# A change to a kernel

A Trainium2 kernel in raw Bass. Each change is traced through the code before it is run; then its result is given, and at the end why.

## The inputs

From the reference program:

~~~python
kernel_name = 'mk_macaron_d1_jaxref_r8_20af90'
~~~

The reference program's inputs, by name, type and shape:

~~~text
L0_attn_x: float32 [8, 256, 128]
L0_attn_Wq: float32 [128, 128]
L0_attn_Wk: float32 [128, 128]
L0_attn_Wv: float32 [256, 128]
L0_attn_Wg: float32 [256, 128]
L0_attn_Wo: float32 [128, 256]
L0_attn_gnorm_w: float32 [64]
L0_ffn_w_red: float32 [128, 16]
L0_ffn_wg: float32 [8, 16]
L0_ffn_w1: float32 [8, 128, 512]
L0_ffn_b1: float32 [8, 512]
L0_ffn_w2: float32 [8, 512, 128]
L0_ffn_b2: float32 [8, 128]
~~~

## The kernel

This version passes the check below. Parts that the changes do not touch are left out, as marked.

~~~python
from contextlib import ExitStack
import numpy as np
import concourse.bass as bass
from concourse import mybir
F32 = mybir.dt.float32
F16 = mybir.dt.float16
I32 = mybir.dt.int32
U32 = mybir.dt.uint32
ALU = mybir.AluOpType
ACT = mybir.ActivationFunctionType
AX = mybir.AxisListType
P = 128
SEQS, T, D = 8, 256, 128
TOKENS = SEQS * T
NT = TOKENS // P
TPS = T // P
E, F, GATE = 8, 512, 16
NF = F // P
NS = (TOKENS + E * (P - 1)) // P
HEADS, DK, DV = 4, 32, 64
VD = HEADS * DV
EPS = 1e-5
ROW_SCALE = 16.0
WEIGHT_SCALE = 64.0
UNSCALE = 1.0 / (ROW_SCALE * WEIGHT_SCALE)
RSQRT_MAGIC = float(0x5F3759DF)
NEWTON_STEPS = 3
C_THRESH = 0
C_IOTA_E = C_THRESH + NT
C_IOTA_S = C_IOTA_E + E
C_BEFORE = C_IOTA_S + NS
C_TOKEN = C_BEFORE + E * E
C_COLS = C_TOKEN + NT
def rope_tables():
    inv_freq = (1.0 / np.float32(10000.0) ** (np.arange(0, DK, 2, dtype=np.float32) / np.float32(DK))).astype(np.float32)
    angle = (np.arange(T, dtype=np.float32)[:, None] * inv_freq[None, :]).astype(np.float64)
    cos = np.tile(np.cos(angle).T, (2 * HEADS, 1))
    sin = np.tile(np.concatenate([-np.sin(angle).T, np.sin(angle).T]), (HEADS, 1))
    gamma = 1.0 - 2.0 ** (-5.0 - np.arange(HEADS))
    grow = np.repeat(gamma[:, None] ** np.arange(T)[None, :], DK, axis=0)
    q_factor = grow * DK ** -0.5 * UNSCALE
    k_factor = UNSCALE / grow
    table = np.stack([cos * q_factor, cos * k_factor, sin * q_factor, sin * k_factor], axis=1)
    return np.ascontiguousarray(table.reshape(P, 4 * T).astype(np.float32))
def small_constants():
    table = np.zeros((P, C_COLS), np.float32)
    table[:, C_THRESH:C_IOTA_E] = P * np.arange(NT)
    table[:, C_IOTA_E:C_IOTA_S] = np.arange(E)
    table[:, C_IOTA_S:C_BEFORE] = np.arange(NS)
    e = np.arange(E)
    table[:, C_BEFORE:C_TOKEN] = (e[None, :] < e[:, None]).astype(np.float32).reshape(-1)
    table[:, C_TOKEN:] = P * np.arange(NT)[None, :] + np.arange(P)[:, None]
    return table
def half_constants():
    i = np.arange(P)
    tile, expert = i // E, i % E
    parts = [
        i[:, None] == i[None, :],
        i[:, None] < i[None, :],
        (expert[:, None] == expert[None, :]) & (tile[:, None] < tile[None, :]),
        np.tile(i, (P, 1)),
        np.ones((P, P)),
        expert[:, None] == np.arange(E)[None, :],
    ]
    return np.concatenate([np.asarray(p, np.float16) for p in parts], axis=1)
def causal_mask():
    i = np.arange(P)
    causal = (i[:, None] <= i[None, :]).astype(np.float32)
    return np.concatenate([np.eye(P, dtype=np.float32), causal, np.ones((P, P), np.float32), causal,
                           (i[:, None] // DV == np.arange(P // DV)[None, :]).astype(np.float32)], axis=1)
class Counter:
    def __init__(self, engine, sem, step=1):
        self.engine, self.sem, self.step, self.count = engine, sem, step, 0
    def mark(self, instruction):
        instruction.then_inc(self.sem, self.step)
        self.count += self.step
        return (self.sem, self.count)
    def wait(self, *marks):
        for m in marks:
            if m is not None:
                self.engine.wait_ge(*m)
def macaron(nc, x, w_proj, w_o, gnorm, w_redT, wg, w1, b1T, w2, b2, rope, consts, halves, masks, out):
    ctx = ExitStack()
    with ctx:
        ctx.enter_context(nc.allow_low_precision("float16 parts are exact splits"))
        def sb(name, shape, dt=F32):
            return ctx.enter_context(nc.sbuf_tensor(name, shape, dt))
        def ring(name, n, shape, dt=F32):
            return [sb(f"{name}{i}", shape, dt) for i in range(n)]
        def sem(name):
            return ctx.enter_context(nc.semaphore(name))
        def dma_counters(name, n):
            return [Counter(None, sem(f"{name}{i}"), 16) for i in range(n)]
# ... lines 94 to 97 left out
        sp = nc.sync
        banks = [ctx.enter_context(nc.psum_tensor(f"bank{i}", [P, 512], F32)) for i in range(8)]
        emptied = [None] * 8
        c32 = sb("c32", [P, C_COLS])
        c16 = sb("c16", [P, 5 * P + E], F16)
        mask_sb = sb("mask_sb", [P, 4 * P + 2])
        rope_sb = sb("rope_sb", [P, 4 * T])
        ident16, before16, tile_before16, iota16, ones16 = (c16[:, k * P:(k + 1) * P] for k in range(5))
        expert16 = c16[:, 5 * P:5 * P + E]
        ident32, score_mask, head_rows = mask_sb[:, 0:P], mask_sb[:, P:4 * P], mask_sb[:, 4 * P:]
        x_sb = sb("x_sb", [P, NT, D])
        row_stats = sb("row_stats", [P, NT, 6])
        row_mean_var = sb("row_mean_var", [P, NT, 2])
        xnT = sb("xnT", [P, 2, TOKENS], F16)
        w_proj32 = sb("w_proj32", [P, 4 * P + 2 * VD])
        w_proj16 = sb("w_proj16", [P, 2, 4 * P + 2 * VD], F16)
# ... lines 114 to 117 left out
        w_stage = sb("w_stage", [P, 2, E * F])
        w1_16 = sb("w1_16", [P, E * NF * 2 * P], F16)
        w2_16 = sb("w2_16", [P, E * NF * 2 * D], F16)
        b1_sb = sb("b1_sb", [P, E * NF])
        b2_sb = sb("b2_sb", [P, E * D])
        rows_dram = [nc.dram_tensor(f"rows{k}", [TOKENS, 2 * D], F16) for k in range(2)]
        y_dram = [nc.dram_tensor(f"y{k}", [NS * P, D], F32) for k in range(2)]
        def load(name, dst, src):
            return Counter(None, sem(f"load_{name}"), 16).mark(sp.dma_start(dst, src))
        LOADS = 2
        x_tiles = x.rearrange("(t p) d -> p t d", p=P)
        x_in = []
        for g in range(LOADS):
            n = NT // LOADS
            x_in.append(load(f"x{g}", x_sb[:, g * n:(g + 1) * n, :], x_tiles[:, g * n:(g + 1) * n, :]))
            if g == 0:
                wg_in = load("wg", wg_sb[:, :], wg)
                w_redT_in = load("w_redT", w_redT_sb[:, :], w_redT)
                masks_in = load("masks", mask_sb[:, :], masks)
                halves_in = load("halves", c16[:, :], halves)
        W_PARTS = 4
        ep = E // W_PARTS
        w1_in, w2_in = [], []
        for g in range(W_PARTS):
            cols = slice(g * ep * F, (g + 1) * ep * F)
            w1_in.append(load(f"w1_{g}", w_stage[:, 0, cols].rearrange("p (e f) -> p e f", e=ep),
                              w1[g * ep:(g + 1) * ep].rearrange("e d f -> d e f")))
        consts_in = load("consts", c32[:, :], consts)
        b1_in = load("b1", b1_sb[:, :], b1T)
        for g in range(W_PARTS):
            cols = slice(g * ep * F, (g + 1) * ep * F)
# ... lines 149 to 181 left out
        COL_GATE = NT // LOADS
        def gate_norms():
            ones = dve.mark(dve.engine.memset(rs_val[:, :], 1.0))
            dve.wait(wg_in)
            m = dve.mark(dve.engine.tensor_tensor(gate_sq[:, :], wg_sb[:, :], wg_sb[:, :], ALU.mult))
            dve.wait(m)
            m = dve.mark(dve.engine.tensor_reduce(gate_ss[:, :], gate_sq[:, :], AX.X, ALU.add))
            dve.wait(m, ones)
            return dve.mark(dve.engine.tensor_scalar(rs_val[0:E, COL_GATE:COL_GATE + 1], gate_ss[:, :], 1e-8, None, ALU.max))
        def gate_weights(rs_ready):
# ... lines 192 to 206 left out
            m = act.mark(act.engine.activation(gate_w16[:, 0, :], gate_w32[:, :], ACT.Copy))
            pool.wait(m)
            return pool.mark(pool.engine.tensor_tensor(gate_w16[:, 1, :], gate_w32[:, :], gate_w16[:, 0, :], ALU.subtract)), scaled
        def weights_hi(hi, src, loaded):
            act.wait(loaded)
            scaled = act.mark(act.engine.activation(src, src, ACT.Copy, scale=WEIGHT_SCALE))
            act.wait(scaled)
            return act.mark(act.engine.activation(hi, src, ACT.Copy))
        def weights_lo(lo, src, hi, hi_ready):
            pool.wait(hi_ready)
            return pool.mark(pool.engine.tensor_tensor(lo, src, hi, ALU.subtract))
        def expert_weights_views(w16, which, g):
            src = w_stage[:, which, g * ep * F:(g + 1) * ep * F].rearrange("p (m c) -> p m c", c=P)
            dst = w16[:, g * ep * 2 * F:(g + 1) * ep * 2 * F].rearrange("p (m h c) -> p m h c", h=2, c=P)
            return src, dst[:, :, 0, :], dst[:, :, 1, :]
        def expert_weights_hi(w16, which, g, loaded):
            src, hi, lo = expert_weights_views(w16, which, g)
            return weights_hi(hi, src, loaded)
        def expert_weights_lo(w16, which, g, hi_ready):
            src, hi, lo = expert_weights_views(w16, which, g)
            return weights_lo(lo, src, hi, hi_ready)
        def split_expert_weights(w16, which, g, loaded):
            return expert_weights_lo(w16, which, g, expert_weights_hi(w16, which, g, loaded))
        def layernorm_stats(tiles, ready):
            marks = []
            for t, m in zip(tiles, ready):
                dve.wait(m)
                marks.append(dve.mark(dve.engine.bn_stats(row_stats[:, t, :], x_sb[:, t, :])))
            for t, m in zip(tiles, marks):
                dve.wait(m)
                m = dve.mark(dve.engine.bn_aggr(row_mean_var[:, t, :], row_stats[:, t, :]))
            return m
        def layernorm_value(col, t0, n, stats_ready, val_read):
            k = ROW_SCALE ** -2
            dve.wait(stats_ready, val_read)
            return dve.mark(dve.engine.tensor_scalar(rs_val[:, col:col + n], row_mean_var[:, t0:t0 + n, 1],
                                                     k, EPS * k, ALU.mult, ALU.add))
        ROW_BUFS = SEQS
# ... lines 245 to 249 left out
        xn16_stored = [None] * ROW_BUFS
        def normalise(seq, buf, col, rs_ready):
            n32 = xn32[buf]
            dve.wait(rs_ready, xn32_read[buf])
            for j in range(TPS):
                t = TPS * seq + j
                m = dve.mark(dve.engine.tensor_scalar(n32[:, j, :], x_sb[:, t, :], row_mean_var[:, t, 0:1],
                                                      rs_out[:, col + j:col + j + 1], ALU.subtract, ALU.mult))
            return m
        def rows_hi(buf, normalised):
            act.wait(normalised, xn16_transposed[buf], xn16_stored[buf])
            return act.mark(act.engine.activation(xn16[buf][:, :, 0, :], xn32[buf][:, :, :], ACT.Copy))
        def rows_lo(buf, hi, lo_engine):
            n32, n16 = xn32[buf], xn16[buf]
            lo_engine.wait(hi)
            lo = lo_engine.mark(lo_engine.engine.tensor_tensor(n16[:, :, 1, :], n32[:, :, :], n16[:, :, 0, :], ALU.subtract))
            xn32_read[buf] = lo
            return lo
        def store_rows(k, seq, buf, split):
            sp.wait_ge(*split)
            rows = rows_dram[k].ap().rearrange("(t p) c -> p t c", p=P)[:, TPS * seq:TPS * (seq + 1), :]
            xn16_stored[buf] = rows_store[buf].mark(
                sp.dma_start(rows, xn16[buf][:, :, :, :].rearrange("p t h d -> p t (h d)")))
            return xn16_stored[buf]
        xnT_read = [None] * SEQS
        def transpose_rows(seq, buf, split, b):
            n16 = xn16[buf]
            b16 = banks[b][:, :].bitcast(F16)
# ... lines 278 to 283 left out
            xn16_transposed[buf] = m
            act.wait(m, xnT_read[seq])
            m = act.mark(act.engine.activation(xnT[:, :, seq * T:(seq + 1) * T],
                                               b16[:, 0:2 * T].rearrange("p (h t) -> p h t", h=2), ACT.Copy))
            emptied[b] = m
            return m
        logits = sb("logits", [P, NT, E])
        def gate_matmuls(seq, xT_ready, w_ready, b):
            def product(j, rows, weights, first, last):
                if j == 0 and first:
                    pe.wait(xT_ready, w_ready, emptied[b])
                t = TPS * seq + j
                m = pe.engine.matmul(banks[b][:, j * E:(j + 1) * E], xnT[:, rows, t * P:(t + 1) * P], gate_w16[:, weights, :],
                                     start=first, stop=last)
                if j == TPS - 1 and last:
                    xnT_read[seq] = pe.mark(m)
            return [lambda j=j, a=a: product(j, *a) for j in range(TPS)
                    for a in ((0, 0, True, False), (0, 1, False, False), (1, 0, False, True))]
        def gate_logits(seq, b):
            act.wait(xnT_read[seq])
            m = act.mark(act.engine.activation(logits[:, TPS * seq:TPS * (seq + 1), :],
                                               banks[b][:, 0:TPS * E].rearrange("p (t e) -> p t e", e=E),
                                               ACT.Copy, scale=UNSCALE))
            emptied[b] = m
            return m
        shape_te = [P, NT, E]
        r_max = sb("r_max", [P, NT])
        r_shift = sb("r_shift", shape_te)
        r_exp = sb("r_exp", shape_te)
        r_sum = sb("r_sum", [P, NT])
        half_score = [sb(f"half_score{k}", [P, NT]) for k in range(2)]
        r_cand = sb("r_cand", shape_te)
        r_expert = sb("r_expert", [P, NT])
        member = sb("member", shape_te, F16)
        count16 = sb("count16", [P, P], F16)
        r_rank = sb("r_rank", shape_te)
        r_total = sb("r_total", [P, E])
        r_cmp = sb("r_cmp", [P, E, NT])
        r_tiles = sb("r_tiles", [P, E])
        r_tri = sb("r_tri", [P, E, E])
        r_start = sb("r_start", [P, E])
        r_start_slot = sb("r_start_slot", [P, E])
        r_posf = sb("r_posf", [P, NT])
        slot_of = [sb(f"slot_of{k}", [P, NT], U32) for k in range(2)]
        r_posi = sb("r_posi", [P, NT], I32)
        r_rowi = sb("r_rowi", [P, NT], I32)
        r_tilei = sb("r_tilei", [P, NT], I32)
        r_rowf = sb("r_rowf", [P, NT])
        r_tilef = sb("r_tilef", [P, NT])
        row_hot = sb("row_hot", [P, NT, P], F16)
        tile_hot = sb("tile_hot", [P, NT, NS])
        tile_token = sb("tile_token", [P, NT, NS], F16)
        token_of = [sb(f"token_of{k}", [P, NS], U32) for k in range(2)]
        s_cmp = sb("s_cmp", [1, NS, E - 1])
        s_expert = sb("s_expert", [1, NS])
        offsets = [sb(f"offsets{k}", [1, 3, NS], I32) for k in range(2)]
        OFF_W, OFF_B1, OFF_B2 = range(3)
        def route(k, logits_ready):
            v = dve.engine
            def step(instruction):
                m = dve.mark(instruction)
                dve.wait(m)
                return m
            def over_experts(a):
                return a.unsqueeze(2).broadcast_to(shape_te)
            dve.wait(logits_ready, consts_in)
            step(v.tensor_reduce(r_max[:, :], logits[:, :, :], AX.X, ALU.max))
            shifted = step(v.tensor_tensor(r_shift[:, :, :], logits[:, :, :], over_experts(r_max[:, :]), ALU.subtract))
            act.wait(shifted)
            exps = act.mark(act.engine.activation(r_exp[:, :, :], r_shift[:, :, :], ACT.Exp))
            iota_e = c32[:, C_IOTA_E:C_IOTA_S].unsqueeze(1).broadcast_to(shape_te)
            step(v.tensor_scalar(r_cand[:, :, :], r_shift[:, :, :], 0.0, float(E), ALU.is_lt, ALU.mult))
            step(v.tensor_tensor(r_cand[:, :, :], r_cand[:, :, :], iota_e, ALU.add))
            step(v.tensor_reduce(r_expert[:, :], r_cand[:, :, :], AX.X, ALU.min))
            m = step(v.tensor_tensor(member[:, :, :], iota_e, over_experts(r_expert[:, :]), ALU.is_equal))
            members = member[:, :, :].rearrange("p t e -> p (t e)")
            counts, ranks, tokens = banks[0], banks[1], banks[2]
            pe.wait(m, emptied[0])
            m = pe.mark(pe.engine.matmul(counts[:, 0:P], members, ones16, start=True, stop=True))
            dve.wait(m)
            m = dve.mark(v.tensor_copy(count16[:, :], counts[:, 0:P]))
            emptied[0] = m
            pe.wait(m, emptied[1])
            pe.engine.matmul(ranks[:, P:P + E], count16[:, :], expert16, start=True, stop=True)
            pe.engine.matmul(ranks[:, 0:P], before16, members, start=True, stop=False)
            ranked = pe.mark(pe.engine.matmul(ranks[:, 0:P], count16[:, :], tile_before16, start=False, stop=True))
            dve.wait(ranked)
            step(v.tensor_copy(r_total[:, :], ranks[:, P:P + E]))
            thresholds = c32[:, C_THRESH:C_IOTA_E].unsqueeze(1).broadcast_to([P, E, NT])
            step(v.tensor_tensor(r_cmp[:, :, :], r_total[:, :].unsqueeze(2).broadcast_to([P, E, NT]), thresholds, ALU.is_gt))
            step(v.tensor_reduce(r_tiles[:, :], r_cmp[:, :, :], AX.X, ALU.add))
            before = c32[:, C_BEFORE:C_TOKEN].rearrange("p (a b) -> p a b", a=E)
            step(v.tensor_tensor(r_tri[:, :, :], r_tiles[:, :].unsqueeze(1).broadcast_to([P, E, E]), before, ALU.mult))
            started = step(v.tensor_reduce(r_start[:, :], r_tri[:, :, :], AX.X, ALU.add))
            step(v.tensor_scalar(r_start_slot[:, :], r_start[:, :], float(P), None, ALU.mult))
            m = step(v.tensor_tensor(r_rank[:, :, :], ranks[:, 0:P].rearrange("p (t e) -> p t e", e=E),
                                     r_start_slot[:, :].unsqueeze(1).broadcast_to(shape_te), ALU.add))
            emptied[1] = m
            step(v.tensor_tensor(r_rank[:, :, :], r_rank[:, :, :], member[:, :, :], ALU.mult))
            step(v.tensor_reduce(r_posf[:, :], r_rank[:, :, :], AX.X, ALU.add))
            step(v.tensor_copy(r_posi[:, :], r_posf[:, :]))
            dve.mark(v.tensor_scalar(r_rowi[:, :], r_posi[:, :], P - 1, None, ALU.bitwise_and))
            split_pos = dve.mark(v.tensor_scalar(r_tilei[:, :], r_posi[:, :], 7, None, ALU.logical_shift_right))
            iota_s = c32[0:1, C_IOTA_S:C_BEFORE].unsqueeze(2).broadcast_to([1, NS, E - 1])
            starts = r_start[0:1, 1:E].unsqueeze(1).broadcast_to([1, NS, E - 1])
            dve.wait(started)
            compared = dve.mark(v.tensor_tensor(s_cmp[:, :, :], starts, iota_s, ALU.is_le))
            dve.wait(split_pos)
            dve.mark(v.tensor_copy(r_rowf[:, :], r_rowi[:, :]))
            located = dve.mark(v.tensor_copy(r_tilef[:, :], r_tilei[:, :]))
            dve.wait(compared)
            experts_known = dve.mark(v.tensor_reduce(s_expert[:, :], s_cmp[:, :, :], AX.X, ALU.add))
            shape_ts = [P, NT, NS]
            iota_ts = c32[:, C_IOTA_S:C_BEFORE].unsqueeze(1).broadcast_to(shape_ts)
            dve.wait(located)
            hot = dve.mark(v.tensor_tensor(tile_hot[:, :, :], iota_ts, r_tilef[:, :].unsqueeze(2).broadcast_to(shape_ts), ALU.is_equal))
            dve.wait(experts_known)
            for row, unit in ((OFF_W, 2 * F), (OFF_B1, NF), (OFF_B2, D)):
                offsets_ready = dve.mark(v.tensor_scalar(offsets[k][:, row, :], s_expert[:, :], float(unit), None, ALU.mult))
            dve.wait(hot)
            dve.mark(v.tensor_tensor(tile_token[:, :, :], tile_hot[:, :, :],
                                     c32[:, C_TOKEN:C_COLS].unsqueeze(2).broadcast_to(shape_ts), ALU.mult))
            pe.wait(emptied[2])
            for t in range(NT):
                m = dve.mark(v.tensor_scalar(row_hot[:, t, :], iota16, r_rowf[:, t:t + 1], None, ALU.is_equal))
                pe.wait(m)
                m = pe.engine.matmul(tokens[:, 0:NS], row_hot[:, t, :], tile_token[:, t, :], start=(t == 0), stop=(t == NT - 1))
            m = pe.mark(m)
            slots_ready = dve.mark(v.tensor_copy(slot_of[k][:, :], r_posf[:, :]))
            dve.wait(m)
            tokens_ready = dve.mark(v.tensor_copy(token_of[k][:, :], tokens[:, 0:NS]))
            emptied[2] = tokens_ready
            dve.wait(exps)
            step(v.tensor_reduce(r_sum[:, :], r_exp[:, :, :], AX.X, ALU.add))
            step(v.reciprocal(half_score[k][:, :], r_sum[:, :]))
            scores_ready = dve.mark(v.tensor_scalar(half_score[k][:, :], half_score[k][:, :], 0.5, None, ALU.mult))
            return slots_ready, scores_ready, tokens_ready, offsets_ready
        GATHERS, SLOTS_T, HIDDEN, RESULTS = 8, 3, 3, 4
        slot_rows = ring("slot_rows", GATHERS, [P, 2, D], F16)
        gather_done = dma_counters("gathered", GATHERS)
        slotT = ring("slotT", SLOTS_T, [P, 2, P], F16)
        hidden32 = ring("hidden32_", HIDDEN, [P, NF, P])
        hidden16 = ring("hidden16_", HIDDEN, [P, 2, NF, P], F16)
        y_sb = ring("y_sb", RESULTS, [P, D])
        y_store = dma_counters("y_stored", RESULTS)
        BANK_T, BANK_UP, BANK_DOWN = (0, 1, 7), (2, 3, 4), (5, 6)
        gathered, transposed, t_copied, up_done, activated, hidden_split, down_done, y_stored = ({} for _ in range(8))
        def load_offsets(eng, k, row, limit, ready):
            regs = [eng.engine.alloc_register(f"off{k}_{row}_{i}") for i in range(NS)]
            eng.wait(ready)
            eng.engine.reg_load(regs, offsets[k][0:1, row, :])
            return [eng.engine.snap(r, min_val=0, max_val=limit) for r in regs]
        def experts(k, rows_stored, tokens_ready, offsets_ready, w1_ready, last_of_w2=None):
            s0, s1 = k * NS, (k + 1) * NS
            w_off = load_offsets(pe, k, OFF_W, (E - 1) * 2 * F, offsets_ready)
            b1_off = load_offsets(act, k, OFF_B1, (E - 1) * NF, offsets_ready)
            b2_off = load_offsets(dve, k, OFF_B2, (E - 1) * D, offsets_ready)
            pool.wait(tokens_ready, *rows_stored)
            pe.wait(w1_ready, *(emptied[b] for b in BANK_T + BANK_UP + BANK_DOWN))
            act.wait(b1_in)
            dve.wait(b2_in)
            def gather(s):
                pool.wait(transposed.get(s - GATHERS))
                gathered[s] = gather_done[s % GATHERS].mark(pool.engine.indirect_dma_start(
                    slot_rows[s % GATHERS][:, :, :].rearrange("p h d -> p (h d)"), None, rows_dram[k].ap(),
                    bass.IndirectOffsetOnAxis(token_of[k][:, s - s0:s - s0 + 1], 0)))
            def transpose(s):
                rows, t16 = slot_rows[s % GATHERS], slotT[s % SLOTS_T]
                b = BANK_T[s % len(BANK_T)]
                b16 = banks[b][:, :].bitcast(F16)
                pe.wait(gathered[s])
                pe.engine.transpose(b16[:, 0:P], rows[:, 0, :], ident16)
                transposed[s] = pe.mark(pe.engine.transpose(b16[:, P:2 * P], rows[:, 1, :], ident16))
                act.wait(transposed[s], up_done.get(s - SLOTS_T))
                t_copied[s] = act.mark(act.engine.activation(t16[:, :, :], b16[:, 0:2 * P].rearrange("p (h t) -> p h t", h=2), ACT.Copy))
                emptied[b] = t_copied[s]
# ... lines 460 to 470 left out
            def activate(s):
                h = hidden32[s % HIDDEN]
                b = BANK_UP[s % len(BANK_UP)]
                act.wait(up_done[s], hidden_split.get(s - HIDDEN))
                bias = b1_sb[:, bass.ds(b1_off[s - s0], NF)]
                for f in range(NF):
                    m = act.mark(act.engine.activation(h[:, f, :], banks[b][:, f * P:(f + 1) * P], ACT.Gelu,
                                                       bias=bias[:, f:f + 1], scale=UNSCALE))
                activated[s] = emptied[b] = m
            def split(s):
                h, parts = hidden32[s % HIDDEN], hidden16[s % HIDDEN]
                dve.wait(activated[s], down_done.get(s - HIDDEN))
                m = dve.mark(dve.engine.tensor_copy(parts[:, 0, :, :], h[:, :, :]))
                dve.wait(m)
                hidden_split[s] = dve.mark(dve.engine.tensor_tensor(parts[:, 1, :, :], h[:, :, :], parts[:, 0, :, :], ALU.subtract))
            def down(s):
                parts = hidden16[s % HIDDEN]
                b = BANK_DOWN[s % len(BANK_DOWN)]
                pe.wait(hidden_split[s])
                for f in range(NF):
                    w = w2_16[:, bass.ds(w_off[s - s0] + 2 * f * D, 2 * D)]
                    if f == 0:
                        pe.engine.matmul(banks[b][:, 0:2 * D], parts[:, 0, f, :], w, start=True, stop=False)
# ... lines 494 to 497 left out
            def finish(s):
                y = y_sb[s % RESULTS]
                b = BANK_DOWN[s % len(BANK_DOWN)]
                dve.wait(down_done[s], y_stored.get(s - RESULTS))
                m = dve.mark(dve.engine.scalar_tensor_tensor(y[:, :], banks[b][:, 0:D], 1.0 / WEIGHT_SCALE,
                                                             b2_sb[:, bass.ds(b2_off[s - s0], D)], ALU.mult, ALU.add))
                dve.wait(m)
                m = dve.mark(dve.engine.scalar_tensor_tensor(y[:, :], banks[b][:, D:2 * D], 1.0 / WEIGHT_SCALE,
                                                             y[:, :], ALU.mult, ALU.add))
                emptied[b] = m
                sp.wait_ge(*m)
                y_stored[s] = y_store[s % RESULTS].mark(sp.dma_start(y_dram[k].ap()[(s - s0) * P:(s - s0 + 1) * P, :], y[:, :]))
            T_AHEAD = SLOTS_T - 1
            for s in range(s0, s0 + GATHERS // 2):
                gather(s)
            w2_ready = last_of_w2() if last_of_w2 is not None else None
            for s in range(s0 + GATHERS // 2, s0 + GATHERS - 1):
                gather(s)
            for s in range(s0, s0 + T_AHEAD):
                transpose(s)
            for s in range(s0, s1 + 2):
                if s + GATHERS - 1 < s1:
                    gather(s + GATHERS - 1)
                if s + T_AHEAD < s1:
                    transpose(s + T_AHEAD)
                if s < s1:
                    up(s)
                    activate(s)
                if s == s0:
                    pe.wait(w2_ready)
                if s0 <= s - 2:
                    down(s - 2)
                if s0 <= s - 1 < s1:
                    split(s - 1)
                if s0 <= s - 2:
                    finish(s - 2)
            return [y_stored[s] for s in range(s1 - RESULTS, s1)]
        BACK = 6
        back = ring("back", BACK, [P, D])
        back_landed = dma_counters("back_landed", BACK)
        fetched, added_back = {}, {}
        def fetch(k, t):
            n = k * NT + t
            pool.wait(added_back.get(n - BACK))
            fetched[n] = back_landed[n % BACK].mark(pool.engine.indirect_dma_start(
                back[n % BACK][:, :], None, y_dram[k].ap(), bass.IndirectOffsetOnAxis(slot_of[k][:, t:t + 1], 0)))
        def add_back(k, t, x_ready=None):
            n = k * NT + t
            dve.wait(fetched[n], x_ready)
            added_back[n] = dve.mark(dve.engine.scalar_tensor_tensor(x_sb[:, t, :], back[n % BACK][:, :], half_score[k][:, t:t + 1],
                                                                     x_sb[:, t, :], ALU.mult, ALU.add))
            return added_back[n]
        rows_stored = []
        group = NT // LOADS
        seqs = group // TPS
        gate_value = gate_norms()
        rs_free = None
        for g in range(LOADS):
            tiles = range(g * group, (g + 1) * group)
            m = layernorm_stats(tiles, [x_in[g]] + [None] * (group - 1))
            m = layernorm_value(0, g * group, group, m, rs_free)
            dve.wait(gate_value if g == 0 else None)
            *_, rs_ready = rsqrt_steps(group + (g == 0), m, [rs_free])
            span = range(g * seqs, (g + 1) * seqs)
            hi, split, xT = {}, {}, {}
            for seq in span:
                normalised = normalise(seq, seq % ROW_BUFS, TPS * seq - g * group, rs_ready)
                hi[seq] = rows_hi(seq % ROW_BUFS, normalised)
            if g == 0:
                gate_ready, _ = gate_weights(rs_ready)
# ... lines 568 to 583 left out
        slots_ready, scores_ready, tokens_ready, offsets_ready = route(0, logits_ready)
        w2_last = expert_weights_hi(w2_16, 1, W_PARTS - 1, w2_in[W_PARTS - 1])
        proj_hi = weights_hi(w_proj16[:, 0, :], w_proj32[:, :], proj_in)
        results_stored = experts(0, rows_stored, tokens_ready, offsets_ready, w1_ready,
                                 lambda: expert_weights_lo(w2_16, 1, W_PARTS - 1, w2_last))
        proj_ready = weights_lo(w_proj16[:, 1, :], w_proj32[:, :], w_proj16[:, 0, :], proj_hi)
        pool.wait(wo_in, gnorm_in)
        wo_ready = pool.mark(pool.engine.tensor_scalar(w_o_sb[:, :, :], w_o_sb[:, :, :], gnorm_sb[:, 0:1], None, ALU.mult))
        CHUNKS = VD // P
# ... lines 593 to 600 left out
        BANK_OUT, BANK_ROWS, BANK_MIX = (0, 1), 2, 7
        BANK_QK, BANK_V, BANK_G = (3, 4), 5, 6
        BANK_SCORE = (3, 4, 5, 6)
        COL_X1, COL_X2, COL_HEAD = 0, TPS, 2 * TPS
        RS_N = COL_HEAD + TPS * HEADS
        (norm1, norm2, split1, split2, xT_ready, qk_done, rot_ready, v_ready, g_ready, scored, masked, mixed,
         squared, heads_gated, projected_out, sums_done, sums_ready, attended) = ({} for _ in range(18))
        def add_first(b):
            tiles = [TPS * b + j for j in range(TPS)]
            added, stats = {}, {}
            def add(t):
                added[t] = add_back(0, t)
            def stat(t):
                dve.wait(added[t])
                stats[t] = dve.mark(dve.engine.bn_stats(row_stats[:, t, :], x_sb[:, t, :]))
            def aggregate(t):
                dve.wait(stats[t])
                stats[t] = dve.mark(dve.engine.bn_aggr(row_mean_var[:, t, :], row_stats[:, t, :]))
# ... lines 619 to 644 left out
        def rotate(b):
            tmp, r = rot_tmp[b % 2], rotated[b % 2]
            dve.wait(rot_ready.get(b - 2))
            for j in range(2):
                dve.wait(qk_done[b, j])
                m = dve.mark(dve.engine.tensor_tensor(tmp[:, j, :], banks[BANK_QK[j]][:, :], rope_sb[:, j * 2 * T:(j + 1) * 2 * T], ALU.mult))
                emptied[BANK_QK[j]] = m
            pool.wait(m, scored.get(b - 2))
            rot_ready[b] = pool.mark(pool.engine.tensor_tensor(r[:, :], tmp[:, 0, :], tmp[:, 1, :], ALU.add))
        def run_next(queue):
            if queue:
                queue.pop(0)()
# ... lines 657 to 703 left out
        def mask(b):
            def head(h):
                dve.wait(scored[b, h], mixed.get(b - 2) if h == 0 else None)
                m = dve.mark(dve.engine.tensor_tensor(weights[b % 2][:, h, :], banks[BANK_SCORE[h]][:, 0:3 * P], score_mask, ALU.mult))
                emptied[BANK_SCORE[h]] = masked[b] = m
            return [lambda h=h: head(h) for h in range(HEADS)]
# ... lines 710 to 721 left out
        def square_heads(b):
            bank = banks[BANK_MIX]
            act.wait(mixed[b], sums_done.get(b - 1))
            squared[b] = act.mark(act.engine.activation(squaresT[:, :, :].rearrange("p c t -> p (c t)"), bank[:, :], ACT.Square))
        def gate_heads(b):
            dve.wait(squared[b], g_ready[b], projected_out.get(b - 2))
            m = dve.mark(dve.engine.tensor_tensor(gatedT[b % 2][:, :, :].rearrange("p c t -> p (c t)"), banks[BANK_MIX][:, :],
                                                  silu_gT[b % 3][:, :, :].rearrange("p c t -> p (c t)"), ALU.mult))
            heads_gated[b] = emptied[BANK_MIX] = m
        def sum_matmuls(b):
            bank = banks[BANK_ROWS]
            per = P // DV
            def product(j, c):
                if j == 0 and c == 0:
                    pe.wait(squared[b], emptied[BANK_ROWS])
                m = pe.engine.matmul(bank[:, j * HEADS + c * per:j * HEADS + (c + 1) * per],
                                     squaresT[:, c, j * P:(j + 1) * P], head_rows, start=True, stop=True)
                if j == TPS - 1 and c == CHUNKS - 1:
                    sums_done[b] = pe.mark(m)
            return [lambda j=j, c=c: product(j, c) for j in range(TPS) for c in range(CHUNKS)]
        def sum_heads(b, val_read):
            act.wait(sums_done[b], val_read)
            sums_ready[b] = act.mark(act.engine.activation(rs_val[:, COL_HEAD:RS_N], banks[BANK_ROWS][:, 0:TPS * HEADS], ACT.Copy,
                                                           bias=EPS, scale=1.0 / DV))
            emptied[BANK_ROWS] = sums_ready[b]
        def project_out(b):
            gT = gatedT[b % 2]
            pe.wait(heads_gated[b], emptied[BANK_OUT[0]], emptied[BANK_OUT[1]])
            for c in range(CHUNKS):
                for j in range(TPS):
                    for r in range(P // DV):
                        rows = slice(r * DV, (r + 1) * DV)
                        col = (c * TPS + j) * D
                        m = pe.engine.matmul(banks[BANK_OUT[r]][:, col:col + D], gT[rows, c, j * P:(j + 1) * P],
                                             w_o_sb[rows, c, :], start=True, stop=True, tile_position=(r * DV, 0))
            projected_out[b] = pe.mark(m)
# ... lines 758 to 771 left out
        def now(i, lag):
            return i - lag if 0 <= i - lag < SEQS else None
        rows2_stored = []
        pool.wait(slots_ready, *results_stored)
        for j in range(TPS):
            fetch(0, j)
        pe.wait(proj_ready, wo_ready)
        dve.wait(rope_in, scores_ready)
        values_ready = []
        rs_free = [rs_free]
        for i in range(SEQS + GATES):
# ... lines 783 to 817 left out
            if mx is not None:
                square_heads(mx)
                gate_heads(mx)
            small = gate_matmuls(gate, x2T_ready, gate_ready, BANK_ROWS) if gate is not None else []
            if proj is not None:
                project_vg(proj, small)
            for product in small:
                product()
            if gate is not None:
                logits_ready = gate_logits(gate, BANK_ROWS)
            small = sum_matmuls(mx) if mx is not None else []
            if sc is not None:
                score(sc, small)
# ... lines 831 to 835 left out
            if att is not None:
                m = add_attention(att, rs_ready)
                values_ready.append(layernorm_value(COL_X2, TPS * att, TPS, m, rs_ready))
            if mx is not None:
                project_out(mx)
            rs_free = [m for m in (norm1.get(norm), norm2.get(norm_2), attended.get(att)) if m is not None] or [rs_ready]
        slots_ready, scores_ready, tokens_ready, offsets_ready = route(1, logits_ready)
        results_stored = experts(1, rows2_stored, tokens_ready, offsets_ready, None)
        out_tiles = out.rearrange("(t p) d -> p t d", p=P)
        out_store = Counter(None, sem("out_stored"), 16)
        pool.wait(slots_ready, *results_stored)
        dve.wait(scores_ready)
        for seq in range(SEQS):
            for j in range(TPS):
                fetch(1, TPS * seq + j)
            for j in range(TPS):
                m = add_back(1, TPS * seq + j)
            sp.wait_ge(*m)
            stored = out_store.mark(sp.dma_start(out_tiles[:, TPS * seq:TPS * (seq + 1), :], x_sb[:, TPS * seq:TPS * (seq + 1), :]))
        sp.wait_ge(*stored)
def kernel(**inputs):
    import concourse.bacc as bacc
    from concourse.bass_utils import run_bass_kernel_spmd
    a = {k: np.asarray(v) for k, v in inputs.items()}
    swap = np.arange(P).reshape(HEADS, 2, DK // 2)[:, ::-1].reshape(-1)
    wq, wk = a["L0_attn_Wq"], a["L0_attn_Wk"]
    arrays = {
        "x": a["L0_attn_x"].reshape(TOKENS, D),
        "w_proj": np.concatenate([wq, wq[swap], wk, wk[swap], a["L0_attn_Wv"], a["L0_attn_Wg"]]).T,
        "w_o": a["L0_attn_Wo"].T,
        "gnorm": np.tile(a["L0_attn_gnorm_w"], 2).reshape(P, 1),
        "w_redT": a["L0_ffn_w_red"].T,
        "wg": a["L0_ffn_wg"],
        "w1": a["L0_ffn_w1"],
        "b1T": a["L0_ffn_b1"].reshape(E * NF, P).T,
        "w2": a["L0_ffn_w2"],
        "b2": a["L0_ffn_b2"],
        "rope": rope_tables(),
        "consts": small_constants(),
        "halves": half_constants(),
        "masks": causal_mask(),
    }
    arrays = {k: np.ascontiguousarray(v) for k, v in arrays.items()}
    nc = bacc.Bacc("TRN2", target_bir_lowering=False, num_devices=1)
    args = [nc.dram_tensor(f"in_{k}", v.shape, mybir.dt.from_np(v.dtype), kind="ExternalInput").ap()
            for k, v in arrays.items()]
    out = nc.dram_tensor("out_x", (TOKENS, D), F32, kind="ExternalOutput").ap()
    macaron(nc, *args, out)
    r = run_bass_kernel_spmd(nc, [{f"in_{k}": v for k, v in arrays.items()}], core_ids=[0])
    return r.results[0]["out_x"].reshape(SEQS, T, D)
~~~

## The check

Each version is built for the chip and then run in the instruction-level simulator with its race detector on. The run must end, and the outputs must be finite and agree with the reference within bounds. A version can fail by a data race, a semaphore race, a deadlock, NaN or inf, wrong values, a read of memory that it has not written, or a refusal by the build. The simulator fills memory that was never written with NaN and refuses most reads of bytes that still belong to an earlier tile.

## Change 1, to the kernel above

~~~diff
--- before.py
+++ after.py
@@ -30,7 +30,8 @@
 C_IOTA_S = C_IOTA_E + E
 C_BEFORE = C_IOTA_S + NS
 C_TOKEN = C_BEFORE + E * E
-C_COLS = C_TOKEN + NT
+C_BACK = C_TOKEN + NT
+C_COLS = C_BACK + NS
 def rope_tables():
     inv_freq = (1.0 / np.float32(10000.0) ** (np.arange(0, DK, 2, dtype=np.float32) / np.float32(DK))).astype(np.float32)
     angle = (np.arange(T, dtype=np.float32)[:, None] * inv_freq[None, :]).astype(np.float64)
@@ -45,11 +46,12 @@
 def small_constants():
     table = np.zeros((P, C_COLS), np.float32)
     table[:, C_THRESH:C_IOTA_E] = P * np.arange(NT)
-    table[:, C_IOTA_E:C_IOTA_S] = np.arange(E)
+    table[:, C_IOTA_E:C_IOTA_S] = np.arange(E) / E
     table[:, C_IOTA_S:C_BEFORE] = np.arange(NS)
     e = np.arange(E)
     table[:, C_BEFORE:C_TOKEN] = (e[None, :] < e[:, None]).astype(np.float32).reshape(-1)
-    table[:, C_TOKEN:] = P * np.arange(NT)[None, :] + np.arange(P)[:, None]
+    table[:, C_TOKEN:C_BACK] = P * np.arange(NT)[None, :] + np.arange(P)[:, None] + 1
+    table[:, C_BACK:] = NS * P - 1 - (P * np.arange(NS)[None, :] + np.arange(P)[:, None])
     return table
 def half_constants():
     i = np.arange(P)
@@ -121,7 +123,8 @@
         b1_sb = sb("b1_sb", [P, E * NF])
         b2_sb = sb("b2_sb", [P, E * D])
         rows_dram = [nc.dram_tensor(f"rows{k}", [TOKENS, 2 * D], F16) for k in range(2)]
-        y_dram = [nc.dram_tensor(f"y{k}", [NS * P, D], F32) for k in range(2)]
+        y_by_slot = nc.dram_tensor("y_by_slot", [NS * P, D], F32)
+        y_by_token = nc.dram_tensor("y_by_token", [NS * P + TOKENS, D], F32)
         def load(name, dst, src):
             return Counter(None, sem(f"load_{name}"), 16).mark(sp.dma_start(dst, src))
         LOADS = 2
@@ -322,9 +325,10 @@
         r_tiles = sb("r_tiles", [P, E])
         r_tri = sb("r_tri", [P, E, E])
         r_start = sb("r_start", [P, E])
-        r_start_slot = sb("r_start_slot", [P, E])
         r_posf = sb("r_posf", [P, NT])
-        slot_of = [sb(f"slot_of{k}", [P, NT], U32) for k in range(2)]
+        slot_of = sb("slot_of", [P, NT], U32)
+        place_of = sb("place_of", [P, NS], U32)
+        r_unused = sb("r_unused", [P, NS])
         r_posi = sb("r_posi", [P, NT], I32)
         r_rowi = sb("r_rowi", [P, NT], I32)
         r_tilei = sb("r_tilei", [P, NT], I32)
@@ -352,8 +356,7 @@
             act.wait(shifted)
             exps = act.mark(act.engine.activation(r_exp[:, :, :], r_shift[:, :, :], ACT.Exp))
             iota_e = c32[:, C_IOTA_E:C_IOTA_S].unsqueeze(1).broadcast_to(shape_te)
-            step(v.tensor_scalar(r_cand[:, :, :], r_shift[:, :, :], 0.0, float(E), ALU.is_lt, ALU.mult))
-            step(v.tensor_tensor(r_cand[:, :, :], r_cand[:, :, :], iota_e, ALU.add))
+            step(v.scalar_tensor_tensor(r_cand[:, :, :], r_shift[:, :, :], 0.0, iota_e, ALU.is_lt, ALU.add))
             step(v.tensor_reduce(r_expert[:, :], r_cand[:, :, :], AX.X, ALU.min))
             m = step(v.tensor_tensor(member[:, :, :], iota_e, over_experts(r_expert[:, :]), ALU.is_equal))
             members = member[:, :, :].rearrange("p t e -> p (t e)")
@@ -368,64 +371,87 @@
             pe.engine.matmul(ranks[:, 0:P], before16, members, start=True, stop=False)
             ranked = pe.mark(pe.engine.matmul(ranks[:, 0:P], count16[:, :], tile_before16, start=False, stop=True))
             dve.wait(ranked)
-            step(v.tensor_copy(r_total[:, :], ranks[:, P:P + E]))
+            own = step(v.tensor_tensor(r_rank[:, :, :], ranks[:, 0:P].rearrange("p (t e) -> p t e", e=E), member[:, :, :], ALU.mult))
+            totals = dve.mark(v.tensor_copy(r_total[:, :], ranks[:, P:P + E]))
+            emptied[1] = totals
+            own_rank = dve.mark(v.tensor_reduce(r_posf[:, :], r_rank[:, :, :], AX.X, ALU.add))
             thresholds = c32[:, C_THRESH:C_IOTA_E].unsqueeze(1).broadcast_to([P, E, NT])
-            step(v.tensor_tensor(r_cmp[:, :, :], r_total[:, :].unsqueeze(2).broadcast_to([P, E, NT]), thresholds, ALU.is_gt))
-            step(v.tensor_reduce(r_tiles[:, :], r_cmp[:, :, :], AX.X, ALU.add))
+            dve.wait(totals)
+            compared = dve.mark(v.tensor_tensor(r_cmp[:, :, :], r_total[:, :].unsqueeze(2).broadcast_to([P, E, NT]), thresholds, ALU.is_gt))
+            dve.wait(own_rank)
+            rank_int = dve.mark(v.tensor_copy(r_posi[:, :], r_posf[:, :]))
+            dve.wait(compared)
+            tiles_known = dve.mark(v.tensor_reduce(r_tiles[:, :], r_cmp[:, :, :], AX.X, ALU.add))
+            dve.wait(rank_int)
+            row_int = dve.mark(v.tensor_scalar(r_rowi[:, :], r_posi[:, :], P - 1, None, ALU.bitwise_and))
+            tile_int = dve.mark(v.tensor_scalar(r_tilei[:, :], r_posi[:, :], 7, None, ALU.logical_shift_right))
             before = c32[:, C_BEFORE:C_TOKEN].rearrange("p (a b) -> p a b", a=E)
-            step(v.tensor_tensor(r_tri[:, :, :], r_tiles[:, :].unsqueeze(1).broadcast_to([P, E, E]), before, ALU.mult))
-            started = step(v.tensor_reduce(r_start[:, :], r_tri[:, :, :], AX.X, ALU.add))
-            step(v.tensor_scalar(r_start_slot[:, :], r_start[:, :], float(P), None, ALU.mult))
-            m = step(v.tensor_tensor(r_rank[:, :, :], ranks[:, 0:P].rearrange("p (t e) -> p t e", e=E),
-                                     r_start_slot[:, :].unsqueeze(1).broadcast_to(shape_te), ALU.add))
-            emptied[1] = m
-            step(v.tensor_tensor(r_rank[:, :, :], r_rank[:, :, :], member[:, :, :], ALU.mult))
-            step(v.tensor_reduce(r_posf[:, :], r_rank[:, :, :], AX.X, ALU.add))
-            step(v.tensor_copy(r_posi[:, :], r_posf[:, :]))
-            dve.mark(v.tensor_scalar(r_rowi[:, :], r_posi[:, :], P - 1, None, ALU.bitwise_and))
-            split_pos = dve.mark(v.tensor_scalar(r_tilei[:, :], r_posi[:, :], 7, None, ALU.logical_shift_right))
-            iota_s = c32[0:1, C_IOTA_S:C_BEFORE].unsqueeze(2).broadcast_to([1, NS, E - 1])
-            starts = r_start[0:1, 1:E].unsqueeze(1).broadcast_to([1, NS, E - 1])
+            dve.wait(tiles_known)
+            earlier = dve.mark(v.tensor_tensor(r_tri[:, :, :], r_tiles[:, :].unsqueeze(1).broadcast_to([P, E, E]), before, ALU.mult))
+            dve.wait(row_int)
+            row_known = dve.mark(v.tensor_copy(r_rowf[:, :], r_rowi[:, :]))
+            dve.wait(tile_int)
+            rank_tile = dve.mark(v.tensor_copy(r_tilef[:, :], r_tilei[:, :]))
+            row_ready = {}
+            def row_mask(t):
+                row_ready[t] = dve.mark(v.tensor_scalar(row_hot[:, t, :], iota16, r_rowf[:, t:t + 1], None, ALU.is_equal))
+            dve.wait(earlier)
+            started = dve.mark(v.tensor_reduce(r_start[:, :], r_tri[:, :, :], AX.X, ALU.add))
+            dve.wait(row_known)
+            row_mask(0)
             dve.wait(started)
-            compared = dve.mark(v.tensor_tensor(s_cmp[:, :, :], starts, iota_s, ALU.is_le))
-            dve.wait(split_pos)
-            dve.mark(v.tensor_copy(r_rowf[:, :], r_rowi[:, :]))
-            located = dve.mark(v.tensor_copy(r_tilef[:, :], r_tilei[:, :]))
-            dve.wait(compared)
-            experts_known = dve.mark(v.tensor_reduce(s_expert[:, :], s_cmp[:, :, :], AX.X, ALU.add))
+            m = dve.mark(v.tensor_tensor(r_rank[:, :, :], r_start[:, :].unsqueeze(1).broadcast_to(shape_te), member[:, :, :], ALU.mult))
+            row_mask(1)
+            dve.wait(m)
+            m = dve.mark(v.tensor_reduce(r_posf[:, :], r_rank[:, :, :], AX.X, ALU.add))
+            row_mask(2)
+            dve.wait(m, rank_tile)
+            located = dve.mark(v.tensor_tensor(r_tilef[:, :], r_posf[:, :], r_tilef[:, :], ALU.add))
+            row_mask(3)
             shape_ts = [P, NT, NS]
             iota_ts = c32[:, C_IOTA_S:C_BEFORE].unsqueeze(1).broadcast_to(shape_ts)
             dve.wait(located)
             hot = dve.mark(v.tensor_tensor(tile_hot[:, :, :], iota_ts, r_tilef[:, :].unsqueeze(2).broadcast_to(shape_ts), ALU.is_equal))
-            dve.wait(experts_known)
+            row_mask(4)
+            dve.wait(hot)
+            tile_ready = dve.mark(v.tensor_tensor(tile_token[:, :, :], tile_hot[:, :, :],
+                                                  c32[:, C_TOKEN:C_BACK].unsqueeze(2).broadcast_to(shape_ts), ALU.mult))
+            pe.wait(tile_ready, emptied[2])
+            for t in range(NT):
+                if t > 4:
+                    row_mask(t)
+                pe.wait(row_ready[t])
+                m = pe.engine.matmul(tokens[:, 0:NS], row_hot[:, t, :], tile_token[:, t, :], start=(t == 0), stop=(t == NT - 1))
+            inverted = pe.mark(m)
+            iota_s = c32[0:1, C_IOTA_S:C_BEFORE].unsqueeze(2).broadcast_to([1, NS, E - 1])
+            starts = r_start[0:1, 1:E].unsqueeze(1).broadcast_to([1, NS, E - 1])
+            step(v.tensor_tensor(s_cmp[:, :, :], starts, iota_s, ALU.is_le))
+            dve.wait(inverted)
+            tokens_ready = dve.mark(v.tensor_scalar(token_of[k][:, :], tokens[:, 0:NS], 1.0, 0.0, ALU.subtract, ALU.max))
+            step(v.tensor_reduce(s_expert[:, :], s_cmp[:, :, :], AX.X, ALU.add))
             for row, unit in ((OFF_W, 2 * F), (OFF_B1, NF), (OFF_B2, D)):
                 offsets_ready = dve.mark(v.tensor_scalar(offsets[k][:, row, :], s_expert[:, :], float(unit), None, ALU.mult))
-            dve.wait(hot)
-            dve.mark(v.tensor_tensor(tile_token[:, :, :], tile_hot[:, :, :],
-                                     c32[:, C_TOKEN:C_COLS].unsqueeze(2).broadcast_to(shape_ts), ALU.mult))
-            pe.wait(emptied[2])
-            for t in range(NT):
-                m = dve.mark(v.tensor_scalar(row_hot[:, t, :], iota16, r_rowf[:, t:t + 1], None, ALU.is_equal))
-                pe.wait(m)
-                m = pe.engine.matmul(tokens[:, 0:NS], row_hot[:, t, :], tile_token[:, t, :], start=(t == 0), stop=(t == NT - 1))
-            m = pe.mark(m)
-            slots_ready = dve.mark(v.tensor_copy(slot_of[k][:, :], r_posf[:, :]))
-            dve.wait(m)
-            tokens_ready = dve.mark(v.tensor_copy(token_of[k][:, :], tokens[:, 0:NS]))
-            emptied[2] = tokens_ready
+            if k == 0:
+                step(v.tensor_scalar(r_tilef[:, :], r_tilef[:, :], float(P), None, ALU.mult))
+                places_ready = dve.mark(v.tensor_tensor(slot_of[:, :], r_tilef[:, :], r_rowf[:, :], ALU.add))
+            else:
+                step(v.scalar_tensor_tensor(r_unused[:, :], tokens[:, 0:NS], 0.0, c32[:, C_BACK:C_COLS], ALU.is_equal, ALU.mult))
+                places_ready = dve.mark(v.scalar_tensor_tensor(place_of[:, :], tokens[:, 0:NS], float(NS * P - 1), r_unused[:, :],
+                                                               ALU.add, ALU.subtract))
+            emptied[2] = places_ready
             dve.wait(exps)
             step(v.tensor_reduce(r_sum[:, :], r_exp[:, :, :], AX.X, ALU.add))
             step(v.reciprocal(half_score[k][:, :], r_sum[:, :]))
             scores_ready = dve.mark(v.tensor_scalar(half_score[k][:, :], half_score[k][:, :], 0.5, None, ALU.mult))
-            return slots_ready, scores_ready, tokens_ready, offsets_ready
-        GATHERS, SLOTS_T, HIDDEN, RESULTS = 8, 3, 3, 4
+            return places_ready, scores_ready, tokens_ready, offsets_ready
+        GATHERS, SLOTS_T, HIDDEN, RESULTS = 8, 3, 3, 6
         slot_rows = ring("slot_rows", GATHERS, [P, 2, D], F16)
         gather_done = dma_counters("gathered", GATHERS)
         slotT = ring("slotT", SLOTS_T, [P, 2, P], F16)
         hidden32 = ring("hidden32_", HIDDEN, [P, NF, P])
         hidden16 = ring("hidden16_", HIDDEN, [P, 2, NF, P], F16)
         y_sb = ring("y_sb", RESULTS, [P, D])
-        y_store = dma_counters("y_stored", RESULTS)
+        y_store, y_scatter = dma_counters("y_stored", RESULTS), dma_counters("y_scattered", RESULTS)
         BANK_T, BANK_UP, BANK_DOWN = (0, 1, 7), (2, 3, 4), (5, 6)
         gathered, transposed, t_copied, up_done, activated, hidden_split, down_done, y_stored = ({} for _ in range(8))
         def load_offsets(eng, k, row, limit, ready):
@@ -433,7 +459,7 @@
             eng.wait(ready)
             eng.engine.reg_load(regs, offsets[k][0:1, row, :])
             return [eng.engine.snap(r, min_val=0, max_val=limit) for r in regs]
-        def experts(k, rows_stored, tokens_ready, offsets_ready, w1_ready, last_of_w2=None):
+        def experts(k, rows_stored, tokens_ready, offsets_ready, w1_ready, last_of_w2=None, places_ready=None):
             s0, s1 = k * NS, (k + 1) * NS
             w_off = load_offsets(pe, k, OFF_W, (E - 1) * 2 * F, offsets_ready)
             b1_off = load_offsets(act, k, OFF_B1, (E - 1) * NF, offsets_ready)
@@ -505,8 +531,14 @@
                 m = dve.mark(dve.engine.scalar_tensor_tensor(y[:, :], banks[b][:, D:2 * D], 1.0 / WEIGHT_SCALE,
                                                              y[:, :], ALU.mult, ALU.add))
                 emptied[b] = m
-                sp.wait_ge(*m)
-                y_stored[s] = y_store[s % RESULTS].mark(sp.dma_start(y_dram[k].ap()[(s - s0) * P:(s - s0 + 1) * P, :], y[:, :]))
+                if k == 0:
+                    sp.wait_ge(*m)
+                    store = sp.dma_start(y_by_slot.ap()[(s - s0) * P:(s - s0 + 1) * P, :], y[:, :])
+                else:
+                    pool.wait(m, places_ready)
+                    store = pool.engine.indirect_dma_start(y_by_token.ap(), bass.IndirectOffsetOnAxis(place_of[:, s - s0:s - s0 + 1], 0),
+                                                           y[:, :], None)
+                y_stored[s] = (y_store, y_scatter)[k][s % RESULTS].mark(store)
             T_AHEAD = SLOTS_T - 1
             for s in range(s0, s0 + GATHERS // 2):
                 gather(s)
@@ -540,7 +572,7 @@
             n = k * NT + t
             pool.wait(added_back.get(n - BACK))
             fetched[n] = back_landed[n % BACK].mark(pool.engine.indirect_dma_start(
-                back[n % BACK][:, :], None, y_dram[k].ap(), bass.IndirectOffsetOnAxis(slot_of[k][:, t:t + 1], 0)))
+                back[n % BACK][:, :], None, y_by_slot.ap(), bass.IndirectOffsetOnAxis(slot_of[:, t:t + 1], 0)))
         def add_back(k, t, x_ready=None):
             n = k * NT + t
             dve.wait(fetched[n], x_ready)
@@ -839,20 +871,25 @@
             if mx is not None:
                 project_out(mx)
             rs_free = [m for m in (norm1.get(norm), norm2.get(norm_2), attended.get(att)) if m is not None] or [rs_ready]
-        slots_ready, scores_ready, tokens_ready, offsets_ready = route(1, logits_ready)
-        results_stored = experts(1, rows2_stored, tokens_ready, offsets_ready, None)
+        places_ready, scores_ready, tokens_ready, offsets_ready = route(1, logits_ready)
+        results_stored = experts(1, rows2_stored, tokens_ready, offsets_ready, None, places_ready=places_ready)
+        for m in results_stored:
+            sp.wait_ge(*m)
+        dve.wait(scores_ready)
+        y_tiles = y_by_token.ap()[NS * P:, :].rearrange("(t p) d -> p t d", p=P)
         out_tiles = out.rearrange("(t p) d -> p t d", p=P)
         out_store = Counter(None, sem("out_stored"), 16)
-        pool.wait(slots_ready, *results_stored)
-        dve.wait(scores_ready)
+        result = sb("result", [P, NT, D])
         for seq in range(SEQS):
-            for j in range(TPS):
-                fetch(1, TPS * seq + j)
-            for j in range(TPS):
-                m = add_back(1, TPS * seq + j)
-            sp.wait_ge(*m)
-            stored = out_store.mark(sp.dma_start(out_tiles[:, TPS * seq:TPS * (seq + 1), :], x_sb[:, TPS * seq:TPS * (seq + 1), :]))
-        sp.wait_ge(*stored)
+            tiles = slice(TPS * seq, TPS * (seq + 1))
+            landed = load(f"result{seq}", result[:, tiles, :], y_tiles[:, tiles, :])
+            dve.wait(landed)
+            for t in range(TPS * seq, TPS * (seq + 1)):
+                m = dve.mark(dve.engine.scalar_tensor_tensor(x_sb[:, t, :], result[:, t, :], half_score[1][:, t:t + 1],
+                                                             x_sb[:, t, :], ALU.mult, ALU.add))
+            act.wait(m)
+            stored = out_store.mark(act.engine.dma_start(out_tiles[:, tiles, :], x_sb[:, tiles, :]))
+        act.wait(stored)
 def kernel(**inputs):
     import concourse.bacc as bacc
     from concourse.bass_utils import run_bass_kernel_spmd
~~~

### Trace

1. The diff, hunk by hunk.
 - `C_BACK` adds NS columns to `c32`.
 - The expert iota becomes e/E, token constants gain +1, and the last columns hold NS*P-1-slot.
 - `y_dram[k]` becomes `y_by_slot` and `y_by_token`.
 - `r_start_slot` goes; `slot_of` is single; `place_of` and `r_unused` are new.
 - `r_cand` is formed by one instruction.
 - `route` is reordered over banks 1 and 2, with `row_mask(t)` issued early.
 - RESULTS goes from 4 to 6; `y_scatter` semaphores are added.
 - In `experts(1)`, `finish` scatters from the Pool queue.
 - `fetch` reads `y_by_slot`.
 - The tail loads `result` on SP, adds on DVE and stores from ACT.

2. Sizes. NS = (2048 + 8*127)//128 = 3064//128 = 23, so NS*P = 2944. `y_by_token` has 2944 + 2048 = 4992 rows. The slices `C_TOKEN:C_BACK` (16) and `C_BACK:C_COLS` (23) match their uses.

3. Does the scaled iota still select one expert? `r_shift` is 0 at the maximum and negative elsewhere, so `is_lt` gives 0 or 1, and adding e/8 gives e/8 at a maximum and at least 1 elsewhere. The minimum is the lowest maximal e/8; eighths are exact in fp32, so `ALU.is_equal` against `iota_e` is exact. All operands are in SBUF on DVE. This closes.

4. Is the position still right? Before, pos = 128*start + rank, then split by 127 and 7. Now rank alone is split: row = rank & 127, tile = (rank >> 7) + start. Since 128*start has zero low bits, the results agree. For start 5 and rank 300: row 44, tile 5+2 = 7; the old pos 940 gives 44 and 7.

5. DVE hazards in the reordered chain; a same-engine read after write needs a semaphore, as the Trainium skill's VectorE page states.
 - `own` is a `step`, so `own_rank` reads a finished `r_rank`.
 - `dve.wait(totals)` precedes `r_cmp`; `dve.wait(own_rank)` precedes `r_posi`; `dve.wait(compared)` precedes `r_tiles`.
 - `dve.wait(rank_int)` precedes the shift and mask, and also protects the later rewrite of `r_posf`.
 - `dve.wait(tiles_known)`, `dve.wait(earlier)` and `dve.wait(started)` cover `r_tri`, `r_start` and the second `r_rank`. The old `r_rank` reader, `own_rank`, was already waited for.
 - `dve.wait(row_known)` comes before `row_mask(0)`.
 - `dve.wait(m, rank_tile)` comes before the in-place `r_tilef` add; `located` before `tile_hot`; `hot` before `tile_token`.
 Every link has its wait.

6. PE side. `pe.wait(tile_ready, emptied[2])` orders `tile_token`; `pe.wait(row_ready[t])` orders masks 0 to 15. For t = 0..4 the marks lie below `tile_ready`, so the waits are already met; from t = 5 each mask is issued just before its wait. In route 1 `row_hot` is rewritten, but DVE waited for `inverted` in route 0. This holds.

7. Can the token constant 2048 lose precision in F16? Values are 1..2048, and F16 holds integers exactly up to 2048. The matmul adds one nonzero product per slot in fp32. An unused slot yields 0. `token_of` = max(tokens-1, 0) lies in 0..2047. Exact, with no index out of bounds.

8. Bank release. `emptied[1] = totals`: the other bank 1 reader, `own`, was waited for earlier. `emptied[2] = places_ready`: for k = 0 that instruction does not read bank 2, but it follows `tokens_ready` in DVE's strict FIFO, on the same counter, so its count covers it. For k = 1 both readers of `tokens` are at or before it. No PE write can meet a reader there.

9. Places. For k = 1: used slot: token+1+2943-0 = 2944+token, at most 4991. Unused slot: 0+2943-(2943-slot) = slot, below 2944. All indices are unique, across all scatters too, and inside 4992 rows. Each instruction has one PSUM input (`tokens`) and one SBUF input, which the PSUM page allows. `r_unused` is a `step`. For k = 0, `slot_of` = 128*tile + row after a `step`; `hot` had finished with `r_tilef`.

10. Do unique indices matter? The DMA page of the Trainium skill warns that a repeated destination row within one scatter keeps one writer. Step 9 shows none repeats. Concurrent scatters touch disjoint rows, so they need no mutual order.

11. Ring of 6. Store s uses counter s%6; `finish(s)` makes DVE wait for `y_stored.get(s - RESULTS)`. For s = 23: `y_stored[17]`, counter 5 of `y_store`, whose buffer 5 it reuses. For s = 45: `y_stored[39]`, counter 3 of `y_scatter`. The scatter itself follows `pool.wait(m, places_ready)`, so `y` and `place_of` are complete. Two stores on one counter never overlap. The returned marks 40..45 cover all six counters, hence every scatter.

12. Can the Pool queue now deadlock? In trip s Pool issues `gather(s+7)`, then the scatter for s-2. That scatter needs `down(s-2)`, behind `transpose(s+2)` and `up(s)` on PE; gathers through s+7 were already issued. The next `gather(s+8)` needs `transposed[s]`, issued two trips earlier. DVE's wait on s-8 names an earlier store, on SP or Pool. At the tail, s = 47 scatters 45 with no gather behind it. No cycle in the printed lines; parts of `experts` are left out.

13. Tail. SP waits for all `results_stored`, then loads token rows of `y_by_token`; all 2048 rows were written, since every token owns one slot. Each `load_result{seq}` has its own semaphore. DVE waits for `landed` and, before, `scores_ready`. `act.wait(m)` takes the last DVE mark of the pair, FIFO covering the first. ACT may issue DMAs. `out_stored` is shared by eight stores, but the only wait is for the full 128, which needs every one.

14. First-half users: `pool.wait(slots_ready, *results_stored)` still receives route 0's `places_ready` and six `y_store` marks, so `fetch(0, t)` reads finished `y_by_slot` rows.

15. Space: growth is about 9.4 KB per partition (`result` 8192, `y_sb` 1024, small columns). Several buffers sit in left-out lines, so the total cannot be formed.

16. Weighing: no fault was found. The riskiest new access is the scatter into `y_by_token`; `pool.wait(m, places_ready)` and the unique places of step 9 close it, and SP's waits close its readers. The residual doubt is SBUF space. The forecast is that the version passes.

Verdict before the run: it passes the check (chance of passing: 85 in 100).

### Result

The version passed the check.

## Why change 1 passed

A near version failed with a data race:

~~~text
RaceCondition: Single-core race (core 0)
WRITE(y_by_token) without proper synchronization with prior op WRITE(y_by_token) that updates y_scattered0 to 16, but this WRITE only waited on y_scattered0 >= 0. Both are SDMA packets (numbered per (queue, engine) ring, over the whole run, in the order their producers registered them): prior is packets on SWDGE queue 0 (qPoolDynamic) engines 9,10,11,12,13,14,15 (#51 on engine 0); current is packets on SWDGE queue 0 (qPoolDynamic) engines 8,9,10,11,12,13,14,15 (#57 on engine 0): the two DMAs spray these bytes over their engines differently (or the simulator does not know which engine moves whi [cut]
[cut]
~~~

From that version to this one:

~~~diff
--- before.py
+++ after.py
@@ -31,5 +31,6 @@
 C_BEFORE = C_IOTA_S + NS
 C_TOKEN = C_BEFORE + E * E
-C_COLS = C_TOKEN + NT
+C_BACK = C_TOKEN + NT
+C_COLS = C_BACK + NS
 def rope_tables():
     inv_freq = (1.0 / np.float32(10000.0) ** (np.arange(0, DK, 2, dtype=np.float32) / np.float32(DK))).astype(np.float32)
@@ -50,5 +51,6 @@
     e = np.arange(E)
     table[:, C_BEFORE:C_TOKEN] = (e[None, :] < e[:, None]).astype(np.float32).reshape(-1)
-    table[:, C_TOKEN:] = P * np.arange(NT)[None, :] + np.arange(P)[:, None] + 1
+    table[:, C_TOKEN:C_BACK] = P * np.arange(NT)[None, :] + np.arange(P)[:, None] + 1
+    table[:, C_BACK:] = NS * P - 1 - (P * np.arange(NS)[None, :] + np.arange(P)[:, None])
     return table
 def half_constants():
@@ -123,5 +125,5 @@
         rows_dram = [nc.dram_tensor(f"rows{k}", [TOKENS, 2 * D], F16) for k in range(2)]
         y_by_slot = nc.dram_tensor("y_by_slot", [NS * P, D], F32)
-        y_by_token = nc.dram_tensor("y_by_token", [1 + TOKENS, D], F32)
+        y_by_token = nc.dram_tensor("y_by_token", [NS * P + TOKENS, D], F32)
         def load(name, dst, src):
             return Counter(None, sem(f"load_{name}"), 16).mark(sp.dma_start(dst, src))
@@ -327,4 +329,5 @@
         slot_of = sb("slot_of", [P, NT], U32)
         place_of = sb("place_of", [P, NS], U32)
+        r_unused = sb("r_unused", [P, NS])
         r_posi = sb("r_posi", [P, NT], I32)
         r_rowi = sb("r_rowi", [P, NT], I32)
@@ -413,5 +416,5 @@
             dve.wait(hot)
             tile_ready = dve.mark(v.tensor_tensor(tile_token[:, :, :], tile_hot[:, :, :],
-                                                  c32[:, C_TOKEN:C_COLS].unsqueeze(2).broadcast_to(shape_ts), ALU.mult))
+                                                  c32[:, C_TOKEN:C_BACK].unsqueeze(2).broadcast_to(shape_ts), ALU.mult))
             pe.wait(tile_ready, emptied[2])
             for t in range(NT):
@@ -433,5 +436,7 @@
                 places_ready = dve.mark(v.tensor_tensor(slot_of[:, :], r_tilef[:, :], r_rowf[:, :], ALU.add))
             else:
-                places_ready = dve.mark(v.tensor_copy(place_of[:, :], tokens[:, 0:NS]))
+                step(v.scalar_tensor_tensor(r_unused[:, :], tokens[:, 0:NS], 0.0, c32[:, C_BACK:C_COLS], ALU.is_equal, ALU.mult))
+                places_ready = dve.mark(v.scalar_tensor_tensor(place_of[:, :], tokens[:, 0:NS], float(NS * P - 1), r_unused[:, :],
+                                                               ALU.add, ALU.subtract))
             emptied[2] = places_ready
             dve.wait(exps)
@@ -872,5 +877,5 @@
             sp.wait_ge(*m)
         dve.wait(scores_ready)
-        y_tiles = y_by_token.ap()[1:, :].rearrange("(t p) d -> p t d", p=P)
+        y_tiles = y_by_token.ap()[NS * P:, :].rearrange("(t p) d -> p t d", p=P)
         out_tiles = out.rearrange("(t p) d -> p t d", p=P)
         out_store = Counter(None, sem("out_stored"), 16)
~~~

The easiest place to break is the scatter `pool.engine.indirect_dma_start(y_by_token.ap(), ...)`. Several scatters are in flight at once: each waits only on `pool.wait(m, places_ready)`, and its predecessors' completions are waited for only when a `y_sb` buffer is reused six slots later. So the destinations must be disjoint between any two scatters fewer than six slots apart; here they are disjoint across all 23.

The lines that ensure this give a used slot the row token+1+2943 = 2944+token, and an unused slot, whose `tokens` value is 0, the row 2943-(2943-slot) = slot. No two slots share a row.

In the near version `place_of` was a plain copy of `tokens`, so every unused slot went to row 0 of a `[1 + TOKENS, D]` buffer. The message reports this: two WRITEs of `y_by_token`, the later having waited on y_scattered0 >= 0 while the earlier raises it to 16. The used slots had the distinct rows token+1, so the shared bytes can only be row 0; the printed part of the message names no row.

The deciding rule comes from the message and the DMA page: sharing a queue does not order two DMAs that write the same bytes, and in the near version no wait on the first's completion semaphore stood between them. The row-0 bytes were never read, since `y_tiles` began at row 1, so the near version's outputs would likely stay right on a chip (not run).

The trace in hindsight. The forecast was right. Steps 9 and 10 decided it: places are unique "across all scatters too", so the scatters "need no mutual order"; that is exactly what the near version lacked. Recounted: NS 23, 2944 + 2048 = 4992 rows, last index 4991, `y_stored[39]` on counter 3, marks 40 to 45 over six counters, out_stored 128; all hold. No step's conclusion is found false; the "both readers" of step 8 are the two in the k = 1 branch, and the third reader of `tokens`, which writes `token_of`, comes before them in the same queue. Step 12 rested partly on left-out lines of `experts`, and step 15 could not form the space total; the build and run settle both for this version. The passing version has no second fault named by the trace.

To carry over. When a change turns ordered stores into indirect scatters with several in flight, compute the destination row of every index, padding slots included, and check that no row repeats within one scatter or between scatters that no completion wait orders.
